# A change to a kernel

A Trainium2 kernel in raw Bass. Each change is traced through the code before it is run; then its result is given, and at the end why.

## The inputs

From the reference program:

~~~python
kernel_name = 'mk_gnn_ffn_d4_gnn_r32_202eb6'
~~~

The reference program's inputs, by name, type and shape:

~~~text
x: float32 [3125, 256]
src: int32 [50000]
dst: int32 [50000]
L0_gnn_W: float32 [256, 256]
L0_gnn_att_src: float32 [4, 64]
L0_gnn_att_dst: float32 [4, 64]
L0_gnn_bias: float32 [256]
L0_ffn_router_w: float32 [8, 256]
L0_ffn_w1: float32 [8, 256, 256]
L0_ffn_b1: float32 [8, 256]
L0_ffn_w2: float32 [8, 256, 256]
L0_ffn_b2: float32 [8, 256]
L1_gnn_W1: float32 [256, 256]
L1_gnn_a1_src: float32 [4, 64]
L1_gnn_a1_dst: float32 [4, 64]
L1_gnn_W2: float32 [256, 256]
L1_gnn_a2_src: float32 [1, 256]
L1_gnn_a2_dst: float32 [1, 256]
L1_ffn_U_i: float32 [256, 256]
L1_ffn_V_i: float32 [256, 256]
L1_ffn_b_i: float32 [256]
L1_ffn_U_f: float32 [256, 256]
L1_ffn_V_f: float32 [256, 256]
L1_ffn_b_f: float32 [256]
L1_ffn_U_c: float32 [256, 256]
L1_ffn_V_c: float32 [256, 256]
L1_ffn_b_c: float32 [256]
L1_ffn_U_o: float32 [256, 256]
L1_ffn_V_o: float32 [256, 256]
L1_ffn_b_o: float32 [256]
L2_gnn_W1: float32 [256, 256]
L2_gnn_b1: float32 [256]
L2_gnn_W2: float32 [256, 256]
L2_gnn_b2: float32 [256]
L2_gnn_W3: float32 [256, 256]
L2_gnn_b3: float32 [256]
L2_ffn_Wr: float32 [256, 8]
L2_ffn_br: float32 [8]
L2_ffn_ln_g: float32 [8, 256]
L2_ffn_ln_b: float32 [8, 256]
L2_ffn_W1: float32 [8, 256, 1024]
L2_ffn_b1: float32 [8, 1024]
L2_ffn_W2: float32 [8, 1024, 256]
L2_ffn_b2: float32 [8, 256]
L3_gnn_W: float32 [256, 256]
L3_ffn_Wg: float32 [256, 8]
L3_ffn_bg: float32 [8]
L3_ffn_W1: float32 [8, 256, 512]
L3_ffn_b1: float32 [8, 512]
L3_ffn_W2: float32 [8, 512, 256]
L3_ffn_b2: float32 [8, 256]
~~~

## The kernel

This version passes the check below. Parts that the changes do not touch are left out, as marked.

~~~python
import concourse.bass as bass
from concourse import mybir
from contextlib import ExitStack, contextmanager
N, E, D = 3125, 50000, 256
P, T = 125, 25
HUGE = 1.0e30
CAP = 3.0e38
TOL = 2.0 ** -18
EPS = 1e-5
W, FOLD, ROWE = 17, 782, 3070
SLOTS = 56
ROWS, LINE, LIST = 4 * W, 32 * 5, 96 * 5
# ... lines 13 to 21 left out
    def by(self, k=1, times=1):
        self.count += k * times
        return self.sem, k
    def at(self, n):
        return self.sem, self.base + n
# ... lines 27 to 49 left out
class Core:
# ... lines 51 to 67 left out
    def softs(self, name, n):
        return [self.sig(f"{name}{i}", "_soft") for i in range(n)]
# ... lines 70 to 75 left out
    def sigs(self, name, n):
        return [self.sig(f"{name}{i}") for i in range(n)]
# ... lines 78 to 87 left out
def indirect(ap):
    return bass.IndirectOffsetOnAxis(ap, 0)
# ... lines 90 to 227 left out
class EdgeTable:
    def __init__(self, k, c):
# ... lines 230 to 251 left out
        self.found_in = k.softs("found_in", 5)
# ... lines 253 to 279 left out
    def gpsimd(self, e):
# ... lines 281 to 288 left out
        for t in range(T):
            e.indirect_dma_start(self.found[t][:, :], None, rows,
                                 indirect(self.rowi[:, t:t + 1])).then_inc(*self.found_in[t // 5].by(16))
# ... lines 292 to 553 left out
    def tensor_first(self, e):
        e.wait_ge(*self.wn_in.at(16))
        e.wait_ge(*self.ab_in.at(16))
        for x in range(2):
            for c in range(2):
                m = e.matmul(self.k.PS[:, 7, 64 * x:64 * x + 2 * self.H], self.wn[:, c, x * 128:x * 128 + 128],
                             self.ab[:, c, :], start=c == 0, stop=c == 1)
        m.then_inc(*self.wa_full.by())
        e.wait_ge(*self.wa_out.at(1))
    def scalar_first(self, e):
        e.wait_ge(*self.wa_full.at(1))
        src = self.k.PS[:, 7, 0:128].rearrange("p (x n) -> p x n", x=2)[:, :, 0:2 * self.H]
        e.activation(self.w[:, :, D:self.n], src, ACT.Copy).then_inc(*self.wa_out.by())
    def banks(self, i):
        return (6 + 2 * i) % 8
    def tensor(self, e):
        k = self.k
        e.wait_ge(*self.w_in.at(16))
        for i, ts in enumerate(PAIRS):
            if i < 4:
                self.turned.wait(e, 3 + i)
            else:
                self.turned.wait(e, 6)
                e.wait_ge(*self.out.at(i - 3))
            for n, t in enumerate(ts):
                for h in range(2):
                    m = e.matmul(k.PS[0:P, self.banks(i) + n, 0:self.n], self.turned.XT[:, h, t * P:t * P + P],
                                 self.w[:, h, :], start=h == 0, stop=h == 1)
            m.then_inc(*self.full.by())
    def scalar(self, e):
        k = self.k
        e.wait_ge(*self.ones_set.at(1))
        for i, ts in enumerate(PAIRS):
            n, b = len(ts), self.banks(i)
            e.wait_ge(*self.full.at(i + 1))
            for x, t in enumerate(ts):
                e.activation(self.ones()[:, t, :, 0:self.C],
                             k.PS[0:P, b + x, 0:D].rearrange("p (h c) -> p h c", c=self.C), ACT.Copy)
            e.activation(self.HA[:, ts[0]:ts[0] + n, self.terms:self.terms + 2 * self.H],
                         k.PS[0:P, b:b + n, D:self.n], ACT.Copy).then_inc(*self.out.by())
    def vector(self, e):
        e.wait_ge(*self.out.at(13))
        e.tensor_copy(self.SD[:, :, :], self.HA[:, :, self.terms:self.terms + 2 * self.H]).then_inc(
            *self.terms_out.by())
class ToTable:
    def __init__(self, k, heads):
        self.k, self.heads, self.out = k, heads, k.sig("table_out")
    def sync(self, e):
        h = self.heads
        rows = self.k.HR.rearrange("(t p) c -> p t c", p=P)
        for i0, i1 in ((0, 4), (4, 7), (7, 10), (10, 12), (12, 13)):
            t0, t1 = 2 * i0, min(2 * i1, T)
            e.wait_ge(*h.out.at(i1))
            two_starts(e, rows[:, t0:t1, :], h.HA[:, t0:t1, 0:h.terms + h.H], self.out)
    def sync_end(self, e):
        e.wait_ge(*self.out.now())
def by_edges(k, HA, SD, loops, close, odd):
    nc = k.nc
    with ExitStack() as ctx:
        ioP, part = k.sb(ctx, [128, P], bf16), k.sb(ctx, [128, T])
        egs = [k.sb(ctx, [128, W, 4]) for _ in range(6)]
        id16 = k.sb(ctx, [128, 128], bf16)
        ids = [k.sb(ctx, [128, W], i32) for _ in range(3)]
        hgs = [k.sb(ctx, [128, W, 264]) for _ in range(4)]
        dts = [k.sb(ctx, [128, W, P], bf16) for _ in range(2)]
        wides = [k.sb(ctx, [128, W, P]) for _ in range(2)]
        DT = k.sb(ctx, [P, W, 128], bf16)
        sls = [k.sb(ctx, [128, W, 5]) for _ in range(2)]
        rows, picks = ([k.sb(ctx, [ROWS, n]) for _ in range(2)] for n in (LIST, P))
        hot_rows = k.sb(ctx, [ROWS, 4 * P])
        off, mx, M = k.sb(ctx, [P, 96]), k.sb(ctx, [P, 4, 96]), k.sb(ctx, [P, 4])
        dm = k.sb(ctx, [P, 9])
        dms = [k.sb(ctx, [P, 3, 9], bf16) for _ in range(2)]
        terms, part9 = k.sb(ctx, [128, W, 9]), k.sb(ctx, [P, 9])
        ses = [k.sb(ctx, [P, 4]) for _ in range(3)]
        lgs = [k.sb(ctx, [128, W, 4]) for _ in range(2)]
        alphas = [k.sb(ctx, [128, W, 4]) for _ in range(2)]
        shares = k.PS[:, 0, 0:4 * W].rearrange("p (w h) -> p w h", h=4)
        rel = k.PS[:, 0, 4 * W:5 * W]
        acc = k.sb(ctx, [P, 4, 65])
# ... lines 634 to 640 stand in the diff
        vs = k.sig("vstep")
        idx_made, dt_made, listed_out, sl_made = (
            k.sig(s) for s in ("idx_made", "dt_made", "listed_out", "sl_made"))
        self_made, self_exp, logit_made, logit_exp = (
            k.sig(s) for s in ("self_made", "self_exp", "logit_made", "logit_exp"))
        expanded, dt_turned, summed = k.sig("expanded"), k.sig("dt_turned"), k.sig("summed")
        set16, widened = k.sig("id16_set"), k.sig("widened")
        rows_token, dm_token, turned_token, terms_token, dt_token, bank_token, wide_token, scaled_token, sum_token = (
# ... lines 649 to 654 stand in the diff
            @block.gpsimd
            def _(e):
                iota(e, ioP[:, :], [[1, P]]).then_inc(*numbered.by())
                iota(e, part[:, :], [[P, T]], up=1).then_inc(*numbered.by())
                adj.gpsimd(e)
                for i in range(T):
                    e.wait_ge(*idx_made.at(i + 1))
# ... lines 662 to 669 stand in the diff
                    row = nc.values_load(
                        k.at[0:1, b:b + 1], engines=[mybir.EngineType.SP], min_val=0, max_val=ROWE - 128,
                        skip_runtime_bounds_check_because="the edges before a block by W, less a half")
                    e.dma_start(eg[:, :, :].rearrange("p w k -> p (w k)"),
                                k.EP[bass.ds(row, 128), :]).then_inc(*arrived.by(16))
                for b in range(4):
                    records(b, egs[b], eg_in[b])
                if odd:
                    records(T - 1, eg_last, last_in)
                if loops:
                    for g, ts in enumerate(GROUPS):
                        e.wait_ge(*hot_rows_made.at(g + 1))
                        e.dma_start(k.PICK[:, ts[0] * P:(ts[-1] + 1) * P],
                                    hot_rows[:, 0:len(ts) * P]).then_inc(*picks_out.by(16))
                for b in range(T):
                    x = b % 2
                    e.wait_ge(*sl_made.at(b + 1))
                    e.dma_start(k.LIN[x][0:ROWS * LINE].rearrange("(p c) -> p c", p=128),
                                sls[x][:, :, :].rearrange("p w c -> p (w c)")).then_inc(*lin_out[x].by(16))
                    if b >= 2:
                        e.wait_ge(*picked.at(b - 1))
                    if loops:
                        e.wait_ge(*picks_out.at(16 * (b // 4 + 1)))
                    e.dma_start(picks[x][:, :], k.PICK[:, b * P:b * P + P]).then_inc(*rows_in[x].by(16))
                    e.wait_ge(*lin_out[x].at(16 * (b // 2 + 1)))
                    for n in range(3):
                        e.dma_start(rows[x][:, n * LINE:n * LINE + LINE],
                                    k.LIN[x][n * LINE:n * LINE + ROWS * LINE].rearrange(
                                        "(r c) -> r c", c=LINE)).then_inc(*rows_in[x].by(16))
                    e.wait_ge(*rows_in[x].at(64 * (b // 2 + 1)))
                    e.sem_inc(rows_token.sem, 1)
                    if b + 4 < T:
                        if b >= 2:
                            e.wait_ge(*sl_made.at(b - 1))
                            e.wait_ge(*dt_made.at(b - 1))
                            if adj.has(b - 2):
                                adj.wait_used(e, b - 2)
                        records(b + 4, egs[(b + 4) % 6], eg_in[(b + 4) % 6])
                    if odd and b == 2:
                        adj.sync(e, T - 1)
                    if adj.has(b - 3):
                        adj.sync(e, b - 3)
                for b in range(T - 3, T):
                    if adj.has(b):
                        adj.sync(e, b)
                if odd:
                    adj.sync_end(e)
            @block.vector
            def _(e):
                e.memset(dm[:, 8:9], 1.0)
                e.tensor_copy(id16[:, :], k.ident[:, :]).then_inc(*set16.by())
                adj.vector_begin(e)
# ... lines 722 to 728 stand in the diff
                    ll, ds = k.PS[0:P, 4, 0:LIST].rearrange("p (e c) -> p e c", c=5), dms[b % 2]
                    d, s4 = SD[:, b, 4:8], SD[:, b, 0:4]
                    e.wait_ge(*picked.at(b + 1))
                    e.tensor_scalar(off[:, :], ll[:, :, 4], part[0:P, b:b + 1], -HUGE, ALU.not_equal,
                                    ALU.mult).then_inc(*vs.by())
                    e.wait_ge(*vs.now())
                    e.tensor_tensor(mx[:, :, :], ll[:, :, 0:4].rearrange("p e h -> p h e"),
                                    off[:, :].unsqueeze(1).broadcast_to([P, 4, 96]),
                                    ALU.add).then_inc(*listed_out.by())
                    e.wait_ge(*listed_out.now())
                    e.tensor_reduce(M[:, :], mx[:, :, :], AX.X, ALU.max).then_inc(*vs.by())
                    if loops:
                        e.wait_ge(*vs.now())
                        e.tensor_tensor(M[:, :], M[:, :], s4, ALU.max).then_inc(*vs.by())
                    e.wait_ge(*vs.now())
                    e.tensor_tensor(M[:, :], M[:, :], d, ALU.add).then_inc(*vs.by())
                    if b >= 2:
                        e.wait_ge(*expanded.at(b - 1))
                    e.tensor_copy(dm[:, 0:4], d)
                    e.wait_ge(*vs.now())
                    e.scalar_tensor_tensor(dm[:, 4:8], M[:, :], 0.2, M[:, :], ALU.mult,
                                           ALU.max).then_inc(*vs.by())
                    e.wait_ge(*vs.now())
                    e.tensor_copy(ds[:, 0, :], dm[:, :]).then_inc(*vs.by())
                    e.wait_ge(*vs.now())
                    e.tensor_tensor(part9[:, :], dm[:, :], ds[:, 0, :], ALU.subtract).then_inc(*vs.by())
                    e.wait_ge(*vs.now())
                    e.tensor_copy(ds[:, 1, :], part9[:, :]).then_inc(*vs.by())
                    e.wait_ge(*vs.now())
                    e.tensor_tensor(ds[:, 2, :], part9[:, :], ds[:, 1, :], ALU.subtract).then_inc(*vs.by())
                    e.wait_ge(*vs.now())
                    e.sem_inc(dm_token.sem, 1)
                    if loops:
                        se = ses[b % 3]
                        e.tensor_tensor(se[:, :], s4, d, ALU.add).then_inc(*vs.by())
                        e.wait_ge(*vs.now())
                        e.scalar_tensor_tensor(se[:, :], se[:, :], 0.2, se[:, :], ALU.mult,
                                               ALU.max).then_inc(*vs.by())
                        e.wait_ge(*vs.now())
                        e.tensor_tensor(se[:, :], se[:, :], dm[:, 4:8], ALU.subtract).then_inc(*self_made.by())
# ... lines 769 to 775 stand in the diff
                    e.wait_ge(*eg_in[b % 6].at(16 * (b // 6 + 1)))
                    if b == 1:
                        e.wait_ge(*widened.at(1))
                    e.tensor_scalar(rel, egs[b % 6][:, :, 0], float(b * P), None, ALU.subtract).then_inc(*vs.by())
                    if b >= 2:
                        e.wait_ge(*dt_turned.at(5 * (b - 1)))
                        e.wait_ge(*widened.at(b - 1))
                    if adj.has(b - 2):
                        adj.wait_used(e, b - 2)
                    if odd and b == 1:
                        adj.wait_used(e, T - 1)
                    e.wait_ge(*vs.now())
                    e.tensor_tensor(dts[b % 2][:, :, :], ioP[:, :].unsqueeze(1).broadcast_to([128, W, P]),
                                    rel.unsqueeze(2).broadcast_to([128, W, P]), ALU.is_equal).then_inc(*dt_made.by())
                    e.wait_ge(*dt_made.now())
                    e.sem_inc(dt_token.sem, 1)
                def last_hot():
                    e.wait_ge(*last_in.at(16))
                    e.tensor_scalar(rel_last[:, :], eg_last[:, :, 0], float((T - 1) * P), None,
                                    ALU.subtract).then_inc(*vs.by())
                    e.wait_ge(*vs.now())
                    e.tensor_tensor(dts[1][:, :, :], ioP[:, :].unsqueeze(1).broadcast_to([128, W, P]),
                                    rel_last[:, :].unsqueeze(2).broadcast_to([128, W, P]),
                                    ALU.is_equal).then_inc(*last_dt.by())
                    adj.vector_hots(e, T - 1, eg_last, range(W))
                def logits(b):
                    lg = lgs[b % 2]
                    parts = k.PS[:, 4, 0:27 * W].rearrange("p (w s c) -> p w s c", s=3, c=9)
                    e.wait_ge(*expanded.at(b + 1))
                    e.tensor_copy(terms[:, :, :], parts[:, :, 2, :]).then_inc(*vs.by())
                    for x in (1, 0):
                        e.wait_ge(*vs.now())
                        e.tensor_tensor(terms[:, :, :], terms[:, :, :], parts[:, :, x, :], ALU.add).then_inc(*vs.by())
                    e.wait_ge(*vs.now())
                    e.sem_inc(terms_token.sem, 1)
                    e.tensor_tensor(lg[:, :, :], hgs[b % 4][:, :, 260:264], terms[:, :, 0:4],
                                    ALU.add).then_inc(*vs.by())
                    e.wait_ge(*vs.now())
                    e.scalar_tensor_tensor(lg[:, :, :], lg[:, :, :], 0.2, lg[:, :, :], ALU.mult,
                                           ALU.max).then_inc(*vs.by())
                    e.wait_ge(*vs.now())
                    e.tensor_tensor(lg[:, :, :], lg[:, :, :], terms[:, :, 4:8],
                                    ALU.subtract).then_inc(*logit_made.by())
                def weigh(b):
                    al, hg = alphas[b % 2], hgs[b % 4]
                    e.wait_ge(*logit_exp.at(b + 1))
                    e.scalar_tensor_tensor(shares, al[:, :, :], CAP,
                                           terms[:, :, 8:9].broadcast_to([128, W, 4]), ALU.min,
                                           ALU.mult).then_inc(*vs.by())
                    e.wait_ge(*vs.now())
                    for w0 in range(0, W, 6):
                        w1 = min(w0 + 6, W)
                        v = hg[:, w0:w1, 0:260].rearrange("p w (h c) -> p w h c", c=65)
                        e.tensor_tensor(v, v, shares[:, w0:w1, :].unsqueeze(3).broadcast_to([128, w1 - w0, 4, 65]),
                                        ALU.mult).then_inc(scaled_token.sem, 1)
                def sums(b):
                    s = k.PS[0:P, sum_bank(b), 0:260].rearrange("p (h c) -> p h c", c=65)
                    e.wait_ge(*summed.at(b + 1))
                    if loops:
                        e.wait_ge(*self_exp.at(b + 1))
                        e.tensor_tensor(acc[:, :, :], HA[:, b, 0:260].rearrange("p (h c) -> p h c", c=65),
                                        ses[b % 3][:, :].unsqueeze(2).broadcast_to([P, 4, 65]),
                                        ALU.mult).then_inc(*vs.by())
                        e.wait_ge(*vs.now())
                        e.tensor_tensor(acc[:, :, :], acc[:, :, :], s, ALU.add).then_inc(*vs.by())
                    else:
                        e.tensor_copy(acc[:, :, :], s).then_inc(*vs.by())
                    e.wait_ge(*vs.now())
                    e.sem_inc(sum_token.sem, 1)
                    close.vector_first(e, b, acc)
                def row_numbers(g):
                    n = len(GROUPS[g]) * P
                    e.wait_ge(*numbers_spread.at(g + 1))
                    if g > 0:
                        e.wait_ge(*picks_out.at(16 * g))
                    e.tensor_scalar(hot_rows[:, 0:n], k.PS[0:ROWS, 5 + 2 * (g % 2), 0:n], part[0:ROWS, 0:1], None,
                                    ALU.is_equal).then_inc(*hot_rows_made.by())
                e.wait_ge(*numbered.at(2))
                indices(0)
                for i in range(T):
# ... lines 856 to 1125 left out
def dense_attention(k, counts, HA, SD, H1):
    nc = k.nc
    with ExitStack() as ctx:
# ... lines 1129 to 1139 left out
        ads_in, neg_in, neg_used = k.sigs("ads_in", 2), k.sigs("neg_in", 3), k.sig("neg_used")
# ... lines 1141 to 1296 left out
class AnyOrder:
# ... lines 1298 to 1320 left out
    def chunk(self, i, gather, terms):
# ... lines 1322 to 1328 left out
        with k.block() as block:
# ... lines 1330 to 1333 left out
            def _(e):
                if gather:
                    e.indirect_dma_start(self.hg[:, :], None, k.HR,
                                         indirect(self.sidx[:, 0:1])).then_inc(self.landed, 16)
                    e.wait_ge(self.landed, 16)
                if terms:
                    e.indirect_dma_start(self.dm[:, :], None, k.DM,
                                         indirect(self.didx[:, 0:1])).then_inc(self.landed, 16)
# ... lines 1342 to 1580 left out
def gat_stage(k, bias, src, WT, WN, AB, H, C, HA, SD, counts=None):
    first = bias is not None
    nc, a = k.nc, k.a
    with ExitStack() as c:
        XT = k.sb(c, [128, 2, N])
        norm = None
        if src is None:
            XN = k.sb(c, [P, T, D])
            x_in, bias_in = k.sigs("x_in", 5), k.sig("bias_in")
# ... lines 1590 to 1921 left out
class Convolution:
# ... lines 1923 to 1926 left out
    def __init__(self, k, ctx, XN, weights, biases, dis, loops, HS=None, room=None):
# ... lines 1928 to 1963 left out
        self.ad_in = k.sigs("ad_in", self.RING)
        self.w_in, self.bias_in = k.sigs("w_in", n), k.sigs("bias_in", max(1, len(biases)))
# ... lines 1966 to 2807 left out
def experts(k, keep, room, hid, scale, norm, out):
    nc = k.nc
    nh, nb, width = keep.nh, (hid + 511) // 512, keep.width
    with ExitStack() as ctx:
# ... lines 2812 to 2831 left out
        row_in, y_stored, got_in = k.softs("row_in", 4), k.softs("y_stored", 4), k.sigs("got_in", 5)
# ... lines 2833 to 2840 left out
        with k.block() as block:
# ... lines 2842 to 2855 left out
            def _(e):
                for i in range(-3, SLOTS + 2):
                    n = i + 3
                    if n < SLOTS:
                        if n >= 4:
                            e.wait_ge(*row_turned.at(n - 3))
                        e.indirect_dma_start(rows[n % 4][:, :], None, k.XR,
                                             indirect(keep.source[:, n:n + 1])).then_inc(*row_in[n % 4].by(16))
                    n = i - 2
                    if 0 <= n < SLOTS:
                        e.wait_ge(*y_out.at(n + 1))
                        e.indirect_dma_start(k.YT, indirect(keep.target[:, n:n + 1]), ys[n % 4][:, :],
# ... lines 2868 to 3055 left out
        k.at = k.sb(top, [128, T], i32)
# ... lines 3057 to 3139 left out
~~~

## The check

Each version is built for the chip and then run in the instruction-level simulator with its race detector on. The run must end, and the outputs must be finite and agree with the reference within bounds. A version can fail by a data race, a semaphore race, a deadlock, NaN or inf, wrong values, a read of memory that it has not written, or a refusal by the build. The simulator fills memory that was never written with NaN and refuses most reads of bytes that still belong to an earlier tile. The race detector takes semaphore waits and drains, with what follows from them, as order. Queue order serves between TensorE's matmuls and transposes, except in the row-tile case below; on another engine it does not order a compute instruction's write after an earlier compute instruction's read, whatever the distance. It also counts as data races, when nothing orders them, two engines on one PSUM bank and 32-partition quadrant, reads included; two matmuls from different row tiles of one tiling mode into one bank and quadrant; and two Pool instructions in which different Q7 cores both read or both write the same 16 partitions, the cores being counted from each operand's start partition. A wait on an engine's compute instruction covers its earlier compute instructions. Most reads of SBUF or PSUM bytes last written under another tensor's name are refused, padding included.

## Change 1, to the kernel above

~~~diff
--- before.py
+++ after.py
@@ -634,7 +634,7 @@
         eg_last, rel_last = k.sb(ctx, [128, W, 4]), k.sb(ctx, [128, W])
         adj = Adjacency(k, ctx, odd, id16)
         numbered = k.sig("numbered")
-        eg_in, hg_in = k.sigs("eg_in", 6), k.softs("hg_in", 4)
+        eg_in, hg_in = k.sigs("eg_in", 6), k.softs("hg_in", 2)
         last_in, last_dt = k.sig("last_eg_in"), k.sig("last_dt_made")
         lin_out, rows_in, picked = k.sigs("lin_out", 2), k.sigs("rows_in", 2), k.sig("rows_picked")
         numbers_spread, hot_rows_made, picks_out = k.sig("numbers_spread"), k.sig("hot_rows_made"), k.sig("picks_out")
@@ -649,6 +649,10 @@
             k.token(s) for s in ("rows_token", "dm_token", "turned_token", "terms_token", "dt_token", "bank_token",
                                "wide_token", "scaled_token", "sum_token"))
         close.signals(k)
+        def gathered(e, b):
+            n = W * (b + 1)
+            e.wait_ge(*hg_in[0].at(16 * ((n + 1) // 2)))
+            e.wait_ge(*hg_in[1].at(16 * (n // 2)))
         def sum_bank(b):
             return 6 if b < T - 1 else 1
         with k.block() as block:
@@ -662,8 +666,11 @@
                     if i >= 4:
                         e.wait_ge(*summed.at(i - 3))
                     for w in range(W):
+                        n = W * i + w
+                        if n >= 2:
+                            e.wait_ge(*hg_in[n % 2].at(16 * (n // 2)))
                         e.indirect_dma_start(hgs[i % 4][:, w, :], None, k.HR,
-                                             indirect(ids[i % 3][:, w:w + 1])).then_inc(*hg_in[i % 4].by(16))
+                                             indirect(ids[i % 3][:, w:w + 1])).then_inc(*hg_in[n % 2].by(16))
             @block.sync
             def _(e):
                 def records(b, eg, arrived):
@@ -722,7 +729,7 @@
                 def indices(b):
                     e.wait_ge(*eg_in[b % 6].at(16 * (b // 6 + 1)))
                     if b >= 3:
-                        e.wait_ge(*hg_in[(b - 3) % 4].at(16 * W * ((b - 3) // 4 + 1)))
+                        gathered(e, b - 3)
                     e.tensor_scalar(ids[b % 3][:, :], egs[b % 6][:, :, 3], 0.0, None,
                                     ALU.max).then_inc(*idx_made.by())
                 def maxima(b):
@@ -769,7 +776,7 @@
                 def spread(b):
                     if b >= 2:
                         e.wait_ge(*lin_out[b % 2].at(16 * (b // 2)))
-                    e.wait_ge(*hg_in[b % 4].at(16 * W * (b // 4 + 1)))
+                    gathered(e, b)
                     e.tensor_copy(sls[b % 2][:, :, 4:5], egs[b % 6][:, :, 0:1])
                     e.tensor_copy(sls[b % 2][:, :, 0:4], hgs[b % 4][:, :, 260:264]).then_inc(*sl_made.by())
                 def hot(b):
~~~

### Trace

**Step 1. The hunks.**
- Hunk 1: `hg_in` goes from four soft signals to two.
- Hunk 2: a new helper `gathered(e, b)` waits on `hg_in[0]` and `hg_in[1]` for counts taken from n = W(b+1).
- Hunk 3: the Pool loop numbers each gather n = W*i + w. From n = 2 it waits on `hg_in[n % 2]`, and it increments that same signal instead of `hg_in[i % 4]`. Source and destination (`k.HR`, `hgs[i % 4]`, `ids[i % 3]`) stay.
- Hunk 4: `indices(b)` calls `gathered(e, b - 3)` before it overwrites `ids[b % 3]`.
- Hunk 5: `spread(b)` calls `gathered(e, b)` before it reads `hgs[b % 4]`.

No shape, tile, bank or SBUF space changes.

**Step 2. The Pool waits, by hand.** W = 17 and T = 25, so n runs from 0 to 424.
- Gathers 0 and 1 go out with no wait, one on each signal.
- n = 2 waits for `hg_in[0]` at 16. The only earlier even gather is 0, which gives 16.
- n = 3 waits for `hg_in[1]` at 16*(3//2) = 16. The earlier odd gather is 1, which gives 16.
- n = 16, the last of block 0, waits for `hg_in[0]` at 128. The earlier even gathers are 0, 2, ..., 14, eight of them, 128.
- n = 17, the first of block 1, waits for `hg_in[1]` at 128. The earlier odd ones are 1, ..., 15, eight, 128.
- A middle trip: n = 204 (i = 12, w = 0) waits for `hg_in[0]` at 1632, and 102 even gathers precede it, 1632.
- n = 424 waits for `hg_in[0]` at 3392, and 212 even gathers precede it, 3392.

Every threshold equals all earlier increments of that parity and never asks for a gather's own. No wait is out of reach, and parity continues correctly over the odd block length.

**Step 3. Can a wait be met by the wrong increments?** The Trainium skill's DMA page warns that two DMAs in flight on one semaphore can fill each other's count, since each of the 16 engines posts its own increment. Here gather n issues only after `hg_in[n % 2]` holds 16*(n//2), which is the full count of every earlier gather on that signal. So at most one gather per signal is in flight, and two in all. A value of 16*k on a signal can come only from its first k gathers, complete. This is narrower than the old form, with seventeen gathers in flight on one signal.

**Step 4. The counts in `gathered`.**
- b = 0: n = 17, so `hg_in[0]` at 16*9 = 144 and `hg_in[1]` at 16*8 = 128. Block 0 holds evens 0..16 (nine) and odds 1..15 (eight). These agree.
- b = 1: n = 34, so both at 272. Gathers 0..33 hold seventeen of each.
- b = 12: n = 221, so 111 evens and 110 odds, 1776 and 1760.
- b = 24: n = 425, so 213 and 212, which are 3408 and 3392, the final values.

Could the 144 be met early by gather 18? Gather 18 itself waits for `hg_in[0]` at 16*9 = 144, so it cannot contribute. If Vector comes late and the value is already higher, the signal only grows and the wait still means that block 0 has landed.

**Step 5. Reuse of `ids`.** Vector writes `ids[b % 3]` in `indices(b)`; gathers of block b-3 read it. For b = 3, `gathered(e, 0)` demands all seventeen gathers of block 0, with reads finished before their full counts. Then `idx_made` rises, and the Pool's `e.wait_ge(*idx_made.at(i + 1))` stands before the gathers of block 3. The slot is protected in both directions.

**Step 6. Reuse of `hgs`.** Block i writes `hgs[i % 4]` after `e.wait_ge(*summed.at(i - 3))`, which covers block i-4; that line is unchanged. Gather i-4 to gather i, write after write, is ordered through `spread`, `weigh` and the sum. `spread(b)` has both parities complete before it reads columns 260:264 of all w. Later Vector readers in `logits(b)` and `weigh(b)` stand behind further waits (`expanded`, `logit_exp`). Their placement in the main loop is in left-out lines, but the strength of the wait in `spread` is the same as before: all gathers of block b.

**Step 7. Is there a cycle?** The Pool now stalls inside a block. Each such wait depends only on a gather already issued two places earlier, and that gather needs nothing more from the Pool's later stream. `indices(b)` waits on gathers of b-3, which need `idx_made` up to b-2 and `summed` up to b-6; neither needs `indices(b)`. `spread(b)` needs block b's indices, as before. The new edges point only backwards in n.

**Step 8. Neighbours and names.** The wait on the Pool between indirect starts has the form already seen in `AnyOrder.chunk`, `e.wait_ge(self.landed, 16)`. `gathered` is defined before the blocks and closes over `hg_in` and `W`; `n` in the Pool loop hides nothing printed there. `hg_in[...]` indices are 0 or 1 everywhere printed. Whether a left-out line of `by_edges` still names `hg_in[2]` cannot be seen; the printed lines show none.

**Step 9. End of the stage and the size of the values.** Does any gather finish with nobody waiting? `spread(24)` waits for 3408 and 3392, the whole totals, so nothing lands after the stage unobserved. The largest count rises from 7*17*16 = 1904 to 3408, plus whatever `base` carries from an earlier use. No maximum semaphore value is checked here, and the lines of `sig` are left out, so no fault rests on it.

**Step 10. Weighing.** The riskiest new access is Vector's read of `hgs[b % 4]` in `spread` under shared, ever-growing signals. The line that closes it is `e.wait_ge(*hg_in[n % 2].at(16 * (n // 2)))`, which keeps one gather per signal in flight and makes every threshold unambiguous. The counts agree for first, middle and last blocks, and no cycle appears. The forecast is a pass, with a small remainder for unseen signal allocation.

Verdict before the run: it passes the check (chance of passing: 90 in 100).

### Result

The version passed the check. It also gave the right result on a Trainium2 chip.

## Why change 1 passed

A near version failed with a semaphore race:

~~~text
SemaphoreRace: Pool (I-736) waits for semaphore $155 main_soft_found_in4 >= 96, which can be met by Pool (I-730) (incremented it to 96) and also by Pool (I-733) (incremented it to 112): on hardware the wait may pass after either.
~~~

From that version to this one:

~~~diff
--- before.py
+++ after.py
@@ -635,5 +635,5 @@
         adj = Adjacency(k, ctx, odd, id16)
         numbered = k.sig("numbered")
-        eg_in, hg_in = k.sigs("eg_in", 6), k.softs("hg_in", 4)
+        eg_in, hg_in = k.sigs("eg_in", 6), k.softs("hg_in", 2)
         last_in, last_dt = k.sig("last_eg_in"), k.sig("last_dt_made")
         lin_out, rows_in, picked = k.sigs("lin_out", 2), k.sigs("rows_in", 2), k.sig("rows_picked")
@@ -650,4 +650,8 @@
                                "wide_token", "scaled_token", "sum_token"))
         close.signals(k)
+        def gathered(e, b):
+            n = W * (b + 1)
+            e.wait_ge(*hg_in[0].at(16 * ((n + 1) // 2)))
+            e.wait_ge(*hg_in[1].at(16 * (n // 2)))
         def sum_bank(b):
             return 6 if b < T - 1 else 1
@@ -663,8 +667,9 @@
                         e.wait_ge(*summed.at(i - 3))
                     for w in range(W):
-                        if w >= 2:
-                            e.wait_ge(*hg_in[i % 4].at(16 * (W * (i // 4) + w - 1)))
+                        n = W * i + w
+                        if n >= 2:
+                            e.wait_ge(*hg_in[n % 2].at(16 * (n // 2)))
                         e.indirect_dma_start(hgs[i % 4][:, w, :], None, k.HR,
-                                             indirect(ids[i % 3][:, w:w + 1])).then_inc(*hg_in[i % 4].by(16))
+                                             indirect(ids[i % 3][:, w:w + 1])).then_inc(*hg_in[n % 2].by(16))
             @block.sync
             def _(e):
@@ -725,5 +730,5 @@
                     e.wait_ge(*eg_in[b % 6].at(16 * (b // 6 + 1)))
                     if b >= 3:
-                        e.wait_ge(*hg_in[(b - 3) % 4].at(16 * W * ((b - 3) // 4 + 1)))
+                        gathered(e, b - 3)
                     e.tensor_scalar(ids[b % 3][:, :], egs[b % 6][:, :, 3], 0.0, None,
                                     ALU.max).then_inc(*idx_made.by())
@@ -772,5 +777,5 @@
                     if b >= 2:
                         e.wait_ge(*lin_out[b % 2].at(16 * (b // 2)))
-                    e.wait_ge(*hg_in[b % 4].at(16 * W * (b // 4 + 1)))
+                    gathered(e, b)
                     e.tensor_copy(sls[b % 2][:, :, 4:5], egs[b % 6][:, :, 0:1])
                     e.tensor_copy(sls[b % 2][:, :, 0:4], hgs[b % 4][:, :, 260:264]).then_inc(*sl_made.by())
~~~

The risk is the new Pool wait between gathers. Its increments come from DMAs, and the DMA page says two DMAs in flight on one semaphore can fill each other's count. The version holds because gather n increments `hg_in[n % 2]` and first runs `e.wait_ge(*hg_in[n % 2].at(16 * (n // 2)))`. That count is every earlier increment of its parity, so one gather per signal is in flight and each value has one source. `gathered` asks for totals of the same kind: 144 and 128 for block 0, 3408 and 3392 for block 24.

The near version kept four signals, one per block, and waited for `16 * (W * (i // 4) + w - 1)` from w = 2. At w = 2 that is one gather's count while w = 0 and w = 1 are both in flight on the signal. The message shows just this: the wait for 96 can be met by I-730 (to 96) or I-733 (to 112). The printed name is `found_in4`; likely `hg_in` reuses that semaphore with base 80, from five gathers of 16, but `sig` is left out. The rule comes from the message and that page. In the kernel before the change each signal was awaited only at whole-block totals, with `summed` before reuse.

The trace in hindsight. Step 3 decided it: gather n issues only after the full count of every earlier gather on its signal, so no value is ambiguous. Step 2's recount agrees (16, 128, 1632, 3392), and so do step 4's (144 and 128, 1776 and 1760, 3408 and 3392). Steps 6, 8 and 9 touched left-out lines (the later `hgs` readers, any other `hg_in` index, `sig`) and said so; step 8's placing of `AnyOrder.chunk` on the Pool also rests on a decorator not printed. The result settles step 8's doubt about `hg_in[2]`, and the chip run step 9's about the larger count, for this kernel.

To carry over. When waits are added between DMAs that share a semaphore, check that each DMA on that semaphore that a wait does not count issues after that wait, or after the full count of the DMAs that the wait counts; otherwise the threshold can be met by more than one of them.
